# A change to a kernel

A Trainium2 kernel in raw Bass. Each change is traced through the code before it is run; then its result is given, and at the end why.

## The inputs

From the reference program:

~~~python
kernel_name = 'mk_vit_tower_d2_tok_img1024_r4_d17c4e'
~~~

The reference program's inputs, by name, type and shape:

~~~text
x: float32 [16, 3, 96, 96]
L0_tok_W: float32 [256, 768]
L0_tok_b: float32 [256]
L0_tok_cls_token: float32 [1, 1, 256]
L0_tok_pos_embed: float32 [1, 37, 256]
L0_attn_W_kv: float32 [256, 64]
L0_attn_g_kv: float32 [64]
L0_attn_W_kdec: float32 [64, 256]
L0_attn_W_vdec: float32 [64, 256]
L0_attn_W_q: float32 [256, 128]
L0_attn_W_qdec: float32 [128, 256]
L0_attn_W_krope: float32 [256, 512]
L0_attn_W_qrope: float32 [128, 512]
L0_attn_W_o: float32 [256, 256]
L0_ffn_shared_up: float32 [1, 256, 1024]
L0_ffn_shared_down: float32 [1, 1024, 256]
L0_ffn_routed_up: float32 [8, 256, 1024]
L0_ffn_routed_down: float32 [8, 1024, 256]
L0_ffn_router_w: float32 [256, 8]
L1_attn_w_in: float32 [256, 256]
L1_attn_w_x: float32 [256, 96]
L1_attn_w_dt: float32 [64, 256]
L1_attn_b_dt: float32 [256]
L1_attn_A_log: float32 [256, 16]
L1_attn_Dp: float32 [256]
L1_ffn_gate_weight: float32 [64, 256]
L1_ffn_e_bias: float32 [64]
L1_ffn_w1: float32 [64, 128, 256]
L1_ffn_w2: float32 [64, 256, 128]
L1_ffn_w3: float32 [64, 128, 256]
L1_ffn_shared_gate: float32 [256, 256]
L1_ffn_shared_up: float32 [256, 256]
L1_ffn_shared_down: float32 [256, 256]
~~~

## The kernel

This version passes the check below. Parts that the changes do not touch are left out, as marked.

~~~python
from contextlib import ExitStack
import numpy as np
import concourse.bass as bass
from concourse import mybir
F32 = mybir.dt.float32
BF16 = mybir.dt.bfloat16
ALU = mybir.AluOpType
ACT = mybir.ActivationFunctionType
AX = mybir.AxisListType
P = 128
B = 16
T = 37
NT = B * T
NTILE = -(-NT // P)
ROWS = [min(P, NT - P * t) for t in range(NTILE)]
NPAD = NTILE * P
HALF = NT // 2
D = 256
KP = 768 // P
LN_EPS = 1e-5
RMS_EPS = 1e-6
NH, HD, RD = 16, 16, 32
R_KV, R_Q = 64, 128
SCALE = float(HD + RD) ** -0.5
IMGS = 3
GR = IMGS * T
GROUPS = [(g * GR, min(GR, NT - g * GR)) for g in range(-(-NT // GR))]
NG = len(GROUPS)
MASKED = -1e30
SCR_ROPE = 16 * NT + NG * NH * 32 + 4 * NT + 2 * NT + 4 * P
SCR_CB = (10 + 1 + 1 + 1 + 1 + 1 + 4 + 4 + 6 + 2) * NT
# ... lines 32 to 35 left out
SHARED = SLOTS0
TS = 192
HS = TS // 2
ITEMS0 = (K0 * NT + (E0 - 1) * (TS - 1)) // TS
CHUNKS = -(-NT // TS)
assert ITEMS0 % SLOTS0 == 0
NS = 16
R_DT = 64
DT_MIN, DT_MAX = 0.001, 0.1
E1, F1 = 66, 128
NR1, NGRP, TOPG, TOPK = 64, 8, 4, 8
CAP = 256
SCALE1 = 2.5
SLOTS1 = 2
NI = 72
W1U = 2 * 2 * F1
W1C = W1U + D
REMOVED = -3e38
def vit_tower(nc, A, out):
    ctx = ExitStack()
    with ctx:
        def sb(name, shape, dt=F32):
            return ctx.enter_context(nc.sbuf_tensor(name, shape, dt))
        def sem(name):
            return ctx.enter_context(nc.semaphore(name))
        PS = ctx.enter_context(nc.psum_tensor("PS", [P, 8, 512], F32))
        h = sb("h", [P, NTILE, D])
        xn = sb("xn", [P, NTILE, D])
        xT = sb("xT", [P, 2, NPAD])
# ... lines 65 to 73 left out
        ones64 = sb("ones64", [R_KV, R_KV])
        before = sb("before", [P, 8, 8])
        cosT = sb("cosT", [P, T])
        sinT = sb("sinT", [P, T])
        sel = sb("sel", [3 * 32, NS, P], BF16)
# ... lines 79 to 84 left out
        w_x = sb("w_x", [P, 2, R_DT + 2 * NS])
        w_dt = sb("w_dt", [R_DT, D])
        b_dt = sb("b_dt", [P, 2])
        a_log = sb("a_log", [P, 2, NS])
        d_p = sb("d_p", [P, 2])
        rw0 = sb("rw0", [P, 2, 8])
        gw1 = sb("gw1", [P, 2, NR1])
        e_bias = sb("e_bias", [P, NR1])
        SCR = 22800
        scratch = sb("scratch", [P, SCR])
        def views(*shapes):
            at, out_ = 0, []
            for rows, shape in shapes:
                n = int(np.prod(shape))
                v = scratch[0:rows, at:at + n]
                if len(shape) > 1:
                    names = "abcd"[:len(shape)]
                    v = v.rearrange(f"p ({' '.join(names)}) -> p {' '.join(names)}",
                                    **{c: s for c, s in zip(names[1:], shape[1:])})
                out_.append(v)
                at += n
            assert at <= SCR, at
            return out_
# ... lines 108 to 131 left out
        by_expert = nc.dram_tensor("by_expert", (ITEMS0 + SLOTS0, 2, HS, D), F32, kind="Internal").ap()
        rows_by_expert = by_expert.rearrange("i j p d -> (i j p) d")
        zeros = sb("zeros", [P, D])
# ... lines 135 to 147 left out
        BEFORE_LAST = ITEMS0 + SLOTS0 + 1
# ... lines 149 to 156 left out
        rank = sb("rank", [P, NTILE, 8])
        BA = 4
        RING = 6
        (u, dt, dtu, spa, spb, bT, cT, dtl, inpT, rest, barA, hs, hc, du) = views(
            (P, (2, NT)), (P, (2, NT)), (P, (2, NT)), (P, (2, NT)), (P, (2, NT)),
            (NS, (NT,)), (NS, (NT,)), (R_DT, (NT,)), (NS, (NT,)), (96, (NT,)),
            (P, (BA, NT)), (P, (2, 2, NT)), (P, (RING, NT)), (P, (2, NT)))
        cb_sb = scratch[:, SCR_CB:SCR_CB + 2 * NT].rearrange("p (b n) -> p b n", b=2)
        inp3 = sb("inp3", [96, NT], BF16)
        c3 = sb("c3", [96, NT], BF16)
# ... lines 167 to 189 left out
        ITERS, COLS = NI, NI + 2
# ... lines 191 to 196 left out
        scan_in = sem("scan_in")
# ... lines 198 to 229 left out
        xeT_mm, xeT_ready = sem("xeT_mm"), sem("xeT_ready")
        yT_ready, yback_mm = sem("yT_ready"), sem("yback_mm")
        up_mm, gelu_done, y_mm, y_taken = sem("up_mm"), sem("gelu_done"), sem("y_mm"), sem("y_taken")
        u_mm, u_ready, dtl_mm, dtl_ready = sem("u_mm"), sem("u_ready"), sem("dtl_mm"), sem("dtl_ready")
        b_mm, b_ready, c_mm, c_ready = sem("b_mm"), sem("b_ready"), sem("c_mm"), sem("c_ready")
        dt_mm, sp_abs, sp_ln, sp_max = sem("dt_mm"), sem("sp_abs"), sem("sp_ln"), sem("sp_max")
        spexp_ready = sem("spexp_ready")
        dt_ready, dtu_ready, a_exp, a_ready = sem("dt_ready"), sem("dtu_ready"), sem("a_exp"), sem("a_ready")
        c3_ready, inp3_ready = sem("c3_ready"), sem("inp3_ready")
        g_mm, inp_ready, ring_ready, du_ready = sem("g_mm"), sem("inp_ready"), sem("ring_ready"), sem("du_ready")
        barA_ready, ib_mm, cb_mm, scanned = sem("barA_ready"), sem("ib_mm"), sem("cb_mm"), sem("scanned")
        cb_ready, hcp_ready, pair_ready, pair_used = (sem(n) for n in ("cb_ready", "hcp_ready", "pair_ready", "pair_used"))
# ... lines 242 to 250 left out
        YG = [(0, 1), (2, 3), (4,)]
        def spread_keys(copy, g, j):
            c0, rows = GROUPS[g]
            r = slice(32 * j, 32 * j + 32)
            return copy(keys[g % 2][r, :, j, 0:rows], qk[r, 1, :, :, c0:c0 + rows].rearrange("p m a n -> p (m a) n"))
        @block.sync
        def _(sp):
# ... lines 258 to 275 left out
                sp.dma_start(dst, A[name]).then_inc(route_in, 16)
            for dst, name in ((w_in[:, :, :], "w_in"), (w_x[:, :, :], "w_x"), (w_dt[:, :], "w_dt"),
                              (b_dt[:, :], "b_dt"), (a_log[:, :, :], "a_log"), (d_p[:, :], "d_p"),
                              (sel[:, :, :], "sel")):
                sp.dma_start(dst, A[name]).then_inc(scan_in, 16)
            sp.dma_start(w0dn[:, SHARED], A["w0dn"][0]).then_inc(dn_in[SHARED], 16)
            sp.wait_ge(rope_mm, 16)
# ... lines 283 to 285 left out
            for s in range(SLOTS0):
                sp.dma_start(rows_by_expert[s * part:(s + 1) * part].rearrange("(p r) d -> p r d", p=P),
                             zeros[:, :].unsqueeze(1).broadcast_to([P, part // P, D])).then_inc(y_out[s], 16)
            for s in range(2):
                sp.dma_start(w1s[:, s, 0:W1U], A["w1"][NR1 + s, :, 0:W1U]).then_inc(w1up_in[s], 16)
# ... lines 291 to 297 left out
            def store_item(k, s):
                sp.wait_ge(y_taken, k + (6 + 1))
                sp.dma_start(by_expert[k].rearrange("j p d -> p j d"),
                             ysb[:, s, :].rearrange("p (j d) -> p j d", j=2)).then_inc(y_out[s], 16)
# ... lines 302 to 333 left out
        def _(pool):
# ... lines 335 to 374 left out
            def fetch(k):
                for t in range(NTILE):
                    nc.gpsimd.indirect_dma_start(
                        yg[0:ROWS[t], k, t, :], None, rows_by_expert,
                        bass.IndirectOffsetOnAxis(ap=slots[0:ROWS[t], k, t:t + 1], axis=0)).then_inc(yg_in[k][t], 16)
            for s in range(SLOTS0):
                pool.wait_ge(y_out[s], before_last[s] * 16 + 16)
            pool.sem_inc(y_some_out, 1)
            pool.wait_ge(y_some_out, 1)
            fetch(1)
            for s in range(SLOTS0):
                pool.wait_ge(y_out[s], iters0 * 16 + 16)
            pool.sem_inc(y_all_out, 1)
            pool.wait_ge(y_all_out, 1)
            fetch(0)
            for n in range(NS):
                pool.wait_ge(cb_ready, n + 1)
                pool.wait_ge(scanned, 2 * n + 2)
                if n >= 3:
                    if n % 2:
                        pool.wait_ge(pair_ready, (n - 1) // 2)
                    else:
                        pool.wait_ge(pair_used, (n - 2) // 2)
                nc.gpsimd.tensor_tensor(hc[:, 3 + n % 3, :], hs[:, n % 2, 1, :], cb_sb[:, n % 2, :],
                                        ALU.mult).then_inc(hcp_ready, 1)
                if n % 2:
                    pool.wait_ge(hcp_ready, n + 1)
# ... lines 402 to 404 left out
        def _(act):
            steps = [0]
            def link(ins):
                steps[0] += 1
                ins.then_inc(act_step, 1)
                act.wait_ge(act_step, steps[0])
            def layernorm(l):
                act.wait_ge(var_ready, l + 1)
                nc.scalar.activation(std[:, :], mv[:, :, 1], ACT.Sqrt, bias=LN_EPS).then_inc(std_ready, 1)
                act.wait_ge(xT_mm, l + 1)
                nc.scalar.copy(xT[:, 1, :], PS[:, 2:4, :].rearrange("p b n -> p (b n)")[:, 0:NPAD]).then_inc(xT_hi, 1)
# ... lines 416 to 423 left out
            def keys_of(g):
                if g >= 2:
                    act.wait_ge(s_mm, 2 * g - 2)
                spread_keys(nc.scalar.copy, g, 0)
                spread_keys(nc.scalar.copy, g, 1).then_inc(keys_act, 1)
# ... lines 429 to 444 left out
            def exps(u):
                rows = GROUPS[u // 2][1]
                p = prob[0:rows, u % 3, :, 0:rows]
                act.wait_ge(s_shift, u + 1)
                nc.scalar.activation(p, p, ACT.Exp, scale=SCALE).then_inc(exp_ready, 1)
                if u % 2 and u // 2 + 2 < NG:
                    keys_of(u // 2 + 2)
# ... lines 452 to 486 left out
                        act.wait_ge(up_mm, i * (SLOTS0 * 4) + (FT0 + s * 4 + z + 1))
                        nc.scalar.activation(hT0[:, 2 * z:2 * z + 2, s * TS:(s + 1) * TS],
                                             PS[:, z, 0:2 * TS].rearrange("p (f n) -> p f n", f=2), ACT.Gelu).then_inc(gelu_done, 1)
            layernorm(2)
            act.wait_ge(scan_in, 7 * 16)
            nc.scalar.activation(a_neg[:, :, :], a_log[:, :, :], ACT.Exp).then_inc(a_exp, 1)
            act.wait_ge(u_mm, 2)
            nc.scalar.copy(u[:, 1, :].rearrange("p (b n) -> p b n", b=2), PS[:, 2:4, 0:HALF]).then_inc(u_ready, 1)
            act.wait_ge(dtl_mm, 1)
            nc.scalar.copy(dtl.rearrange("p (b n) -> p b n", b=2), PS[0:R_DT, 4:6, 0:HALF]).then_inc(dtl_ready, 1)
            for c in range(2):
                act.wait_ge(dt_mm, c + 1)
                nc.scalar.activation(spa[:, c, :].rearrange("p (b n) -> p b n", b=2), PS[:, 2 * c:2 * c + 2, 0:HALF], ACT.Abs,
                                     bias=b_dt[:, c:c + 1]).then_inc(sp_abs, 1)
            for c in range(2):
                act.wait_ge(sp_abs, c + 1)
                nc.scalar.activation(spa[:, c, :], spa[:, c, :], ACT.Exp, scale=-1.0).then_inc(spexp_ready, 1)
            act.wait_ge(spexp_ready, 2)
            for c in range(2):
                nc.scalar.activation(spa[:, c, :], spa[:, c, :], ACT.Ln, bias=1.0).then_inc(sp_ln, 1)
            act.wait_ge(b_mm, 1)
            nc.scalar.copy(bT.rearrange("p (b n) -> p b n", b=2), PS[0:NS, 6:8, 0:HALF]).then_inc(b_ready, 1)
            act.wait_ge(c_mm, 1)
            nc.scalar.copy(cT.rearrange("p (b n) -> p b n", b=2), PS[0:NS, 4:6, 0:HALF]).then_inc(c_ready, 1)
            act.wait_ge(a_ready, 1)
            act.wait_ge(ring_ready, 1)
            for n in range(NS):
# ... lines 514 to 519 left out
                    nc.scalar.activation(barA[:, k % BA, :].rearrange("p (b t) -> p b t", b=B)[:, :, 1:T],
                                         dt[:, c, :].rearrange("p (b t) -> p b t", b=B)[:, :, 1:T], ACT.Exp,
                                         scale=a_neg[:, c, n:n + 1]).then_inc(barA_ready, 1)
                act.wait_ge(cb_mm, n + 1)
                if n >= 2:
                    act.wait_ge(hc_ready, n - 1)
                    act.wait_ge(hcp_ready, n - 1)
                nc.scalar.copy(cb_sb[:, n % 2, :], PS[:, 5:7, :].rearrange("p b n -> p (b n)")[:, 0:NT]).then_inc(cb_ready, 1)
            layernorm(3)
            act.wait_ge(r1_mm, 1)
            nc.scalar.activation(scores[:, :, :].rearrange("p t e -> p (t e)"), PS[:, 7, 0:NTILE * NR1],
                                 ACT.Sigmoid).then_inc(sig_ready, 1)
            def silu_of(x):
                for n in range(2):
                    act.wait_ge(gu_mm, x * 2 + (n + 1))
                    nc.scalar.activation(silu_g[:, n, :], PS[:, 2 * n, 0:HALF], ACT.Silu).then_inc(silu_ready, 1)
# ... lines 536 to 543 left out
        def _(dve):
            steps = [0]
            def step(ins):
                steps[0] += 1
                ins.then_inc(dve_step, 1)
            def settle():
                dve.wait_ge(dve_step, steps[0])
            def link(ins):
                step(ins)
                settle()
            def layernorm(l, with_stats=False):
                for t in range(0 if with_stats else NTILE):
                    step(nc.vector.bn_stats(stats[:, t, :], h[:, t, :]))
                settle()
                for t in range(NTILE):
                    last = nc.vector.bn_aggr(mv[:, t, :], stats[:, t, :])
                last.then_inc(var_ready, 1)
                dve.wait_ge(std_ready, l + 1)
                link(nc.vector.reciprocal(rstd[:, :], std[:, :]))
                for t in range(NTILE):
                    nc.vector.tensor_scalar(xn[:, t, :], h[:, t, :], mv[:, t, 0:1], rstd[:, t:t + 1],
                                            ALU.subtract, ALU.mult).then_inc(xn_ready, 1)
                dve.wait_ge(xT_mm, l + 1)
                nc.vector.tensor_copy(xT[:, 0, :], PS[:, 0:2, :].rearrange("p b n -> p (b n)")[:, 0:NPAD]).then_inc(xT_lo, 1)
            def rank_of(score):
                sj = score.unsqueeze(2).broadcast_to([P, NTILE, 8, 8])
                se = score.unsqueeze(3).broadcast_to([P, NTILE, 8, 8])
                step(nc.vector.tensor_tensor(cmp_gt[:, :, :, :], sj, se, ALU.is_gt))
                link(nc.vector.tensor_tensor(cmp_eq[:, :, :, :], sj, se, ALU.is_equal))
                link(nc.vector.tensor_tensor(cmp_eq[:, :, :, :].rearrange("p t e j -> p t (e j)"),
                                             cmp_eq[:, :, :, :].rearrange("p t e j -> p t (e j)"),
                                             before[:, :, :].rearrange("p e j -> p (e j)").unsqueeze(1).broadcast_to([P, NTILE, 64]),
                                             ALU.mult))
                link(nc.vector.tensor_tensor(cmp_gt[:, :, :, :], cmp_gt[:, :, :, :], cmp_eq[:, :, :, :], ALU.add))
                link(nc.vector.tensor_reduce(rank[:, :, :], cmp_gt[:, :, :, :], AX.X, ALU.add))
            nc.vector.memset(zerosb[:, :], 0.0).then_inc(zerosb_ready, 1)
            step(nc.vector.memset(inp3[:, :], 0.0))
            step(nc.vector.memset(c3[:, :], 0.0))
            link(nc.vector.memset(h[:, NTILE - 1, :], 0.0))
            for t in range(NTILE):
# ... lines 584 to 595 left out
            def table(tab):
                return tab[:, :].unsqueeze(1).broadcast_to([P, 8, T])
# ... lines 598 to 608 left out
            def keys_of(g):
                if g >= 2:
                    dve.wait_ge(s_mm, 2 * g - 2)
                spread_keys(nc.vector.tensor_copy, g, 2)
                spread_keys(nc.vector.tensor_copy, g, 3).then_inc(keys_dve, 1)
# ... lines 614 to 618 left out
            def shift_scores(u):
# ... lines 620 to 622 left out
                S = PS[0:rows, 2 * x:2 * x + 2, 0:4 * GR].rearrange("p j (m n) -> p j m n", m=4)[:, :, :, 0:rows]
# ... lines 624 to 631 left out
            def sums(u):
                rows = GROUPS[u // 2][1]
                rs = rsum[0:rows, 8 * (u % 2):8 * (u % 2) + 8]
                dve.wait_ge(exp_ready, u + 1)
                if u >= 2:
                    dve.wait_ge(p_ready, u - 1)
                link(nc.vector.tensor_reduce(rs, prob[0:rows, u % 3, :, 0:rows], AX.X, ALU.add))
                nc.vector.reciprocal(rs, rs).then_inc(sums_ready, 1)
            def add_attention(t):
                dve.wait_ge(wo_mm, t + 1)
                nc.vector.tensor_tensor(h[0:ROWS[t], t, :], PS[0:ROWS[t], 6, 0:D], h[0:ROWS[t], t, :],
                                        ALU.add).then_inc(h_attn, 1)
                dve.wait_ge(h_attn, t + 1)
                step(nc.vector.bn_stats(stats[:, t, :], h[:, t, :]))
# ... lines 646 to 657 left out
            def over_e(v, n=8):
                return v[:, :].unsqueeze(2).broadcast_to([P, NTILE, n])
# ... lines 660 to 744 left out
            dve.wait_ge(a_exp, 1)
            nc.vector.tensor_scalar(a_neg[:, :, :], a_neg[:, :, :], -1.0, None, ALU.mult).then_inc(a_ready, 1)
            nc.vector.memset(barA.rearrange("p r (b t) -> p r b t", b=B)[:, :, :, 0:1], 0.0).then_inc(ring_ready, 1)
            dve.wait_ge(u_mm, 1)
            nc.vector.tensor_copy(u[:, 0, :].rearrange("p (b n) -> p b n", b=2), PS[:, 0:2, 0:HALF]).then_inc(u_ready, 1)
            def split3(parts, x):
                link(nc.vector.tensor_copy(parts[0:NS, :], x))
                link(nc.vector.tensor_tensor(rest[32:32 + NS, :], x, parts[0:NS, :], ALU.subtract))
                link(nc.vector.tensor_copy(parts[32:32 + NS, :], rest[32:32 + NS, :]))
                link(nc.vector.tensor_tensor(rest[64:64 + NS, :], rest[32:32 + NS, :], parts[32:32 + NS, :], ALU.subtract))
                return nc.vector.tensor_copy(parts[64:64 + NS, :], rest[64:64 + NS, :])
            for c in range(2):
                dve.wait_ge(sp_abs, c + 1)
                step(nc.vector.tensor_scalar(spb[:, c, :].rearrange("p (b n) -> p b n", b=2), PS[:, 2 * c:2 * c + 2, 0:HALF],
                                             b_dt[:, c:c + 1], 0.0, ALU.add, ALU.max))
            settle()
            nc.vector.tensor_scalar(spb, spb, DT_MAX - DT_MIN, DT_MIN, ALU.mult, ALU.add).then_inc(sp_max, 1)
            dve.wait_ge(u_ready, 2)
            for c in range(2):
                last = nc.vector.tensor_scalar(du[:, c, :], u[:, c, :], d_p[:, c:c + 1], None, ALU.mult)
            last.then_inc(du_ready, 1)
            dve.wait_ge(sp_max, 1)
            for c in range(2):
                dve.wait_ge(sp_ln, c + 1)
                nc.vector.scalar_tensor_tensor(dt[:, c, :], spa[:, c, :], DT_MAX - DT_MIN, spb[:, c, :], ALU.mult,
                                               ALU.add).then_inc(dt_ready, 1)
                dve.wait_ge(dt_ready, c + 1)
                nc.vector.tensor_tensor(dtu[:, c, :], dt[:, c, :], u[:, c, :], ALU.mult).then_inc(dtu_ready, 1)
            dve.wait_ge(c_ready, 1)
            split3(c3, cT).then_inc(c3_ready, 1)
            dve.wait_ge(g_mm, 1)
            dve.wait_ge(b_ready, 1)
            nc.vector.tensor_tensor(inpT.rearrange("p (b n) -> p b n", b=2), PS[0:NS, 6:8, 0:HALF],
                                    bT.rearrange("p (b n) -> p b n", b=2), ALU.mult).then_inc(inp_ready, 1)
            dve.wait_ge(inp_ready, 1)
            split3(inp3, inpT).then_inc(inp3_ready, 1)
            IB = PS[:, 3:5, :].rearrange("p b n -> p (b n)")[:, 0:NT]
            for n in range(NS):
                dve.wait_ge(ib_mm, n + 1)
                for c in range(2):
                    k = 2 * n + c
                    dve.wait_ge(barA_ready, k + 1)
                    if n >= 2:
                        dve.wait_ge((hc_ready, hcp_ready)[c], n - 1)
                    nc.vector.tensor_tensor_scan(hs[:, n % 2, c, :], barA[:, k % BA, :], IB, 0.0, ALU.mult, ALU.add).then_inc(scanned, 1)
                dve.wait_ge(cb_ready, n + 1)
                dve.wait_ge(scanned, 2 * n + 1)
# ... lines 792 to 800 left out
            def hidden(x, slot, halves=(0, 1)):
                for n in halves:
                    dve.wait_ge(silu_ready, x * 2 + (n + 1))
                    nc.vector.tensor_tensor(hT1[:, slot, n * HALF:(n + 1) * HALF], silu_g[:, n, :], PS[:, 2 * n + 1, 0:HALF],
                                            ALU.mult).then_inc(hT_ready, 1)
# ... lines 806 to 886 left out
        def _(pe):
            mm = nc.tensor.matmul
            def keep_busy(bank, n):
                for _ in range(n):
                    mm(PS[:, bank, :], zerosb[:, 0:P], zerosb[:, :], start=True, stop=True)
            def transpose_xn(l):
                if l == 0:
                    pe.wait_ge(ident_in, 16)
                for t in range(NTILE):
                    pe.wait_ge(xn_ready, NTILE * l + t + 1)
                    for c in range(2):
                        last = nc.tensor.transpose(PS[:, 2 * c + t // 4, (t % 4) * P:(t % 4 + 1) * P],
                                                   xn[:, t, c * P:(c + 1) * P], ident[:, :])
                last.then_inc(xT_mm, 1)
                pe.wait_ge(xT_lo, l + 1)
                pe.wait_ge(xT_hi, l + 1)
            def half(n):
                return slice(n * HALF, (n + 1) * HALF)
# ... lines 905 to 957 left out
            def scores_of(u):
# ... lines 959 to 965 left out
                for m in (2 * x, 2 * x + 1):
                    S = PS[0:rows, m, 0:4 * GR].rearrange("p (j n) -> p j n", j=4)[:, :, 0:rows]
# ... lines 968 to 971 left out
            def transpose_p(u):
                rows = GROUPS[u // 2][1]
                pe.wait_ge(p_ready, u + 1)
                for q in range(2):
                    k = 2 * u + q
                    if k >= 2:
                        pe.wait_ge(pt_ready, k - 1)
                    for y in range(4):
                        last = nc.tensor.transpose(PS[0:rows, 4 + k % 2, y * GR:y * GR + rows], prob[0:rows, u % 3, 4 * q + y, 0:rows],
                                                   ident[0:rows, 0:rows])
                    last.then_inc(pt_mm, 1)
            def times_v(u):
                g, x = divmod(u, 2)
                rows = GROUPS[g][1]
                if x == 0 and g:
                    pe.wait_ge(o_ready, g)
                pe.wait_ge(pt_ready, 2 * u + 2)
                for y in range(8):
                    m, j = 2 * x + y // 4, y % 4
                    last = mm(PS[32 * j:32 * j + 32, 7, m * GR:m * GR + rows], vpad[0:rows, g, 8 * x + y, :],
                              probT[0:rows, x, y, 0:rows], start=True, stop=True)
                last.then_inc(pv_mm, 1)
            def wait_busily(u):
                pe.wait_ge(s_shift, u + 2)
                keep_busy(0, 7)
            def project_out(t):
                pe.wait_ge(o_ready, t + 2)
                if t:
                    pe.wait_ge(h_attn, t)
                for m in range(4):
                    last = mm(PS[0:ROWS[t], 6, 0:D], OT[:, m, t * P:t * P + ROWS[t]], wo[:, m, :], start=m == 0, stop=m == 3)
                last.then_inc(wo_mm, 1)
# ... lines 1004 to 1045 left out
            def transpose_item(s):
                for j in range(2):
                    for c in range(2):
                        last = nc.tensor.transpose(PS[:, 7, c * TS + j * HS:c * TS + (j + 1) * HS],
                                                   xe[:, s, j * D + c * P:j * D + (c + 1) * P], ident[0:HS, 0:HS])
                last.then_inc(xeT_mm, 1)
# ... lines 1052 to 1055 left out
            with pe.Fori(0, iters0) as i:
                for s in range(SLOTS0):
# ... lines 1058 to 1067 left out
                    for c in range(2):
# ... lines 1069 to 1073 left out
                        last.then_inc(y_mm, 1)
                    pe.wait_ge(xe_in[1 - s], i * 16 + (16 if s == 0 else 32))
                    transpose_item(1 - s)
                    for c in range(2):
                        pe.wait_ge(yT_ready, i * (SLOTS0 * 2) + (2 * s + c + 1))
                        for j in range(2):
                            last = nc.tensor.transpose(PS[0:HS, 6, j * D + c * P:j * D + (c + 1) * P],
                                                       yT[:, c, j * HS:(j + 1) * HS], ident[:, :])
                    last.then_inc(yback_mm, 1)
            pe.wait_ge(yg_in[0][0], 16)
            keep_busy(7, 14)
            transpose_xn(2)
            pe.wait_ge(scan_in, 7 * 16)
            for c in range(2):
                for n in range(2):
                    for k in range(2):
                        last = mm(PS[:, 2 * c + n, 0:HALF], w_in[:, k, c * P:(c + 1) * P], xT[:, k, half(n)], start=k == 0, stop=k == 1)
                last.then_inc(u_mm, 1)
            keep_busy(7, 4)
            pe.wait_ge(u_ready, 2)
            def project(bank, rows, w, done):
                for n in range(2):
                    for k in range(2):
                        last = mm(PS[0:rows, bank + n, 0:HALF], w_x[:, k, w:w + rows], u[:, k, half(n)], start=k == 0, stop=k == 1)
                last.then_inc(done, 1)
            project(4, R_DT, 0, dtl_mm)
            keep_busy(7, 3)
            pe.wait_ge(dtl_ready, 1)
            for c in range(2):
                for n in range(2):
                    last = mm(PS[:, 2 * c + n, 0:HALF], w_dt[:, c * P:(c + 1) * P], dtl[:, half(n)], start=True, stop=True)
                last.then_inc(dt_mm, 1)
            project(6, NS, R_DT, b_mm)
            project(4, NS, R_DT + NS, c_mm)
            pe.wait_ge(b_ready, 1)
            pe.wait_ge(a_ready, 1)
            for k in range(2):
                pe.wait_ge(dtu_ready, k + 1)
                for n in range(2):
                    last = mm(PS[0:NS, 6 + n, 0:HALF], a_neg[:, k, :], dtu[:, k, half(n)], start=k == 0, stop=k == 1)
            last.then_inc(g_mm, 1)
            for bank in range(3):
                mm(PS[:, bank, :], zerosb[:, 0:P], zerosb[:, :], start=True, stop=False, skip_group_check=True)
            pe.wait_ge(du_ready, 1)
            def add_to_y(src, c):
                for t in range(NTILE):
                    last = mm(PS[0:ROWS[t], t // 2, (t % 2) * D + c * P:(t % 2) * D + (c + 1) * P],
                              src[:, t * P:t * P + ROWS[t]], ident[:, :], start=False, stop=False, skip_group_check=True)
                return last
            def broadcast(bank, row, n, done):
                mm(PS[:, bank, 0:512], sel[:, n, :], row[:, 0:512], start=True, stop=True)
                mm(PS[:, bank + 1, 0:NT - 512], sel[:, n, :], row[:, 512:NT], start=True, stop=True).then_inc(done, 1)
            def add_products(n):
                pe.wait_ge(hc_ready, n + 1)
                add_to_y(hc[:, n % 3, :], 0).then_inc(hc_used, 1)
                if n % 2:
                    pe.wait_ge(pair_ready, (n + 1) // 2)
                    add_to_y(hc[:, 3 + n % 3, :], 1).then_inc(pair_used, 1)
            for c in range(2):
                add_to_y(du[:, c, :], c)
            pe.wait_ge(c3_ready, 1)
            pe.wait_ge(inp3_ready, 1)
            for n in range(NS):
                if n:
                    pe.wait_ge(scanned, 2 * n)
                broadcast(3, inp3, n, ib_mm)
                if n:
                    pe.wait_ge(cb_ready, n)
                broadcast(5, c3, n, cb_mm)
                if n >= 2:
                    add_products(n - 2)
            add_products(NS - 2)
            add_products(NS - 1)
# ... lines 1147 to 1155 left out
            def expert_up(s, halves=(0, 1)):
                for n in halves:
                    for j in range(2):
                        for c in range(2):
                            w = (2 * j + c) * F1
                            last = mm(PS[:, 2 * n + j, 0:HALF], w1s[:, s, w:w + F1], xT[:, c, half(n)], start=c == 0, stop=c == 1)
                    last.then_inc(gu_mm, 1)
            def expert_down(s, x, grps=(0, 1, 2)):
                for grp in grps:
                    tiles = YG[grp]
                    pe.wait_ge(hT_ready, x * 2 + (1 if grp == 0 else 2))
                    pe.wait_ge(y1_taken, x * 3 + (grp + 1))
                    for t in tiles:
                        last = mm(PS[0:ROWS[t], 4 + grp, (t % 2) * D:(t % 2 + 1) * D],
                                  hT1[:, s, t * P:t * P + ROWS[t]], w1s[:, s, 4 * F1:4 * F1 + D], start=True, stop=True)
                    last.then_inc(y1_mm, 1)
# ... lines 1172 to 1208 left out
SCHEDULE = []
# ... lines 1210 to 1221 left out
ROPE_ORDER = [(w, m) for m in range(4) for w in range(2)]
def shape_constants():
# ... lines 1224 to 1234 left out
    cosT, sinT = np.ones((P, T), f), np.zeros((P, T), f)
    for j in range(4):
        cosT[32 * j + 16:32 * j + 32] = np.cos(fr).T
        sinT[32 * j + 16:32 * j + 32] = np.sin(fr).T
    sel = np.zeros((3, 32, NS, P), bf)
    sel[:, np.arange(NS), np.arange(NS)] = 1
    sel = sel.reshape(96, NS, P)
    before = np.broadcast_to(np.tril(np.ones((8, 8), f), -1), (P, 8, 8))
    valid = (np.arange(NPAD) < NT).astype(f).reshape(NTILE, P).T
    e = np.arange(NR1, dtype=f)
    return dict(validb=valid.astype(bf), upto=np.triu(np.ones((NR1, NR1), f)).astype(bf),
                place=np.ascontiguousarray(np.broadcast_to(np.arange(1, NI + 1, dtype=f), (NR1, NI))),
                numbers=np.stack([e, e + 1, np.ones(NR1, f)], 1),
                rowsel=rowsel, ident=np.eye(P, dtype=f), identb=np.eye(P, dtype=f).astype(bf),
                onesb=np.ones((P, P), bf), upperb=np.triu(np.ones((P, P), f), 1).astype(bf),
                maskb=np.ascontiguousarray(np.broadcast_to(np.where(ok, 0.0, MASKED).astype(f)[:, None, :], (GR, 4, GR))).astype(bf),
                ones64=np.full((R_KV, R_KV), 1.0 / R_KV, f), cosT=cosT, sinT=sinT, sel=sel,
                before=np.ascontiguousarray(before))
def rows_first(w, k=P):
    return w.reshape(w.shape[0] // k, k, w.shape[1]).transpose(1, 0, 2)
def head_quads(w, width, parts):
    o = np.zeros((w.shape[0], 4, 4, 32), w.dtype)
    w4 = w.reshape(w.shape[0], 4, 4, width)
    for (a, b), at in parts:
        o[:, :, :, at:at + b - a] = w4[:, :, :, a:b]
    return o.reshape(w.shape[0], 4, 128)
def kernel(**inputs):
    import concourse.bacc as bacc
    from concourse.bass_utils import run_bass_kernel_spmd
    I = {k: np.asarray(v) for k, v in inputs.items()}
# ... lines 1265 to 1290 left out
    a["w0up"] = up.reshape(E0, 2, P, F0).transpose(0, 2, 1, 3)
    a["w0dn"] = dn.reshape(E0, FT0, P, D).transpose(0, 2, 1, 3)
    a["w_in"] = rows_first(I["L1_attn_w_in"])
    a["w_x"] = rows_first(I["L1_attn_w_x"])
    a["w_dt"] = I["L1_attn_w_dt"]
    a["b_dt"] = I["L1_attn_b_dt"].reshape(2, P).T
    a["a_log"] = rows_first(I["L1_attn_A_log"])
# ... lines 1298 to 1304 left out
    def gated(w):
        return w.transpose(0, 2, 1).reshape(E1, 2, P, F1).transpose(0, 2, 1, 3).reshape(E1, P, 2 * F1)
# ... lines 1307 to 1310 left out
    for name, v in a.items():
        v = np.ascontiguousarray(v)
        arrays[f"in_{name}"] = v
        aps[name] = nc.dram_tensor(f"in_{name}", v.shape, mybir.dt.from_np(v.dtype), kind="ExternalInput").ap()
    out = nc.dram_tensor("out_0", (NT, D), F32, kind="ExternalOutput").ap()
# ... lines 1316 to 1319 left out
~~~

## The check

Each version is built for the chip and then run in the instruction-level simulator with its race detector on. The run must end, and the outputs must be finite and agree with the reference within bounds. A version can fail by a data race, a semaphore race, a deadlock, NaN or inf, wrong values, a read of memory that it has not written, or a refusal by the build. The simulator fills memory that was never written with NaN and refuses most reads of bytes that still belong to an earlier tile.

## Change 1, to the kernel above

~~~diff
--- before.py
+++ after.py
@@ -85,6 +85,12 @@
         w_x = sb("w_x", [P, 2, R_DT + 2 * NS])
         w_dt = sb("w_dt", [R_DT, D])
         b_dt = sb("b_dt", [P, 2])
+        w_inT = sb("w_inT", [P, 2, D])
+        sel_f = sb("sel_f", [NS, 2, P])
+        BC = 48
+        dtlow_w = sb("dtlow_w", [R_DT, D])
+        dt_w = sb("dt_w", [P, 2, D])
+        bc_w = sb("bc_w", [P, 2, BC])
         a_log = sb("a_log", [P, 2, NS])
         d_p = sb("d_p", [P, 2])
         rw0 = sb("rw0", [P, 2, 8])
@@ -157,9 +163,9 @@
         rank = sb("rank", [P, NTILE, 8])
         BA = 4
         RING = 6
-        (u, dt, dtu, spa, spb, bT, cT, dtl, inpT, rest, barA, hs, hc, du) = views(
+        (u, dt, dtu, spa, spb, bT, cT, inpT, rest, barA, hs, hc, du) = views(
             (P, (2, NT)), (P, (2, NT)), (P, (2, NT)), (P, (2, NT)), (P, (2, NT)),
-            (NS, (NT,)), (NS, (NT,)), (R_DT, (NT,)), (NS, (NT,)), (96, (NT,)),
+            (NS, (NT,)), (NS, (NT,)), (NS, (NT,)), (96, (NT,)),
             (P, (BA, NT)), (P, (2, 2, NT)), (P, (RING, NT)), (P, (2, NT)))
         cb_sb = scratch[:, SCR_CB:SCR_CB + 2 * NT].rearrange("p (b n) -> p b n", b=2)
         inp3 = sb("inp3", [96, NT], BF16)
@@ -230,12 +236,16 @@
         xeT_mm, xeT_ready = sem("xeT_mm"), sem("xeT_ready")
         yT_ready, yback_mm = sem("yT_ready"), sem("yback_mm")
         up_mm, gelu_done, y_mm, y_taken = sem("up_mm"), sem("gelu_done"), sem("y_mm"), sem("y_taken")
-        u_mm, u_ready, dtl_mm, dtl_ready = sem("u_mm"), sem("u_ready"), sem("dtl_mm"), sem("dtl_ready")
-        b_mm, b_ready, c_mm, c_ready = sem("b_mm"), sem("b_ready"), sem("c_mm"), sem("c_ready")
+        u_mm, u_ready = sem("u_mm"), sem("u_ready")
+        dtlow_mm, dtlow_ready, fused_mm, fused_ready = (
+            sem(n) for n in ("dtlow_mm", "dtlow_ready", "fused_mm", "fused_ready"))
+        bcw_zero = sem("bcw_zero")
+        bc_mm, b_ready, c_ready = sem("bc_mm"), sem("b_ready"), sem("c_ready")
+        c_part, c_rest, inp_part, inp_rest = (sem(n) for n in ("c_part", "c_rest", "inp_part", "inp_rest"))
+        sp_taken = sem("sp_taken")
         dt_mm, sp_abs, sp_ln, sp_max = sem("dt_mm"), sem("sp_abs"), sem("sp_ln"), sem("sp_max")
         spexp_ready = sem("spexp_ready")
         dt_ready, dtu_ready, a_exp, a_ready = sem("dt_ready"), sem("dtu_ready"), sem("a_exp"), sem("a_ready")
-        c3_ready, inp3_ready = sem("c3_ready"), sem("inp3_ready")
         g_mm, inp_ready, ring_ready, du_ready = sem("g_mm"), sem("inp_ready"), sem("ring_ready"), sem("du_ready")
         barA_ready, ib_mm, cb_mm, scanned = sem("barA_ready"), sem("ib_mm"), sem("cb_mm"), sem("scanned")
         cb_ready, hcp_ready, pair_ready, pair_used = (sem(n) for n in ("cb_ready", "hcp_ready", "pair_ready", "pair_used"))
@@ -276,7 +286,7 @@
                 sp.dma_start(dst, A[name]).then_inc(route_in, 16)
             for dst, name in ((w_in[:, :, :], "w_in"), (w_x[:, :, :], "w_x"), (w_dt[:, :], "w_dt"),
                               (b_dt[:, :], "b_dt"), (a_log[:, :, :], "a_log"), (d_p[:, :], "d_p"),
-                              (sel[:, :, :], "sel")):
+                              (sel[:, :, :], "sel"), (w_inT[:, :, :], "w_inT"), (sel_f[:, :, :], "sel_f")):
                 sp.dma_start(dst, A[name]).then_inc(scan_in, 16)
             sp.dma_start(w0dn[:, SHARED], A["w0dn"][0]).then_inc(dn_in[SHARED], 16)
             sp.wait_ge(rope_mm, 16)
@@ -387,6 +397,16 @@
             pool.sem_inc(y_all_out, 1)
             pool.wait_ge(y_all_out, 1)
             fetch(0)
+            pool.wait_ge(c_part, 1)
+            nc.gpsimd.tensor_tensor(rest[32:32 + NS, :], cT, c3[0:NS, :], ALU.subtract).then_inc(c_rest, 1)
+            pool.wait_ge(c_part, 2)
+            nc.gpsimd.tensor_tensor(rest[64:64 + NS, :], rest[32:32 + NS, :], c3[32:32 + NS, :], ALU.subtract).then_inc(c_rest, 1)
+            pool.wait_ge(inp_part, 1)
+            pool.wait_ge(c_rest, 2)
+            nc.gpsimd.tensor_tensor(rest[32:32 + NS, :], inpT, inp3[0:NS, :], ALU.subtract).then_inc(inp_rest, 1)
+            pool.wait_ge(c_part, 3)
+            pool.wait_ge(inp_part, 2)
+            nc.gpsimd.tensor_tensor(rest[64:64 + NS, :], rest[32:32 + NS, :], inp3[32:32 + NS, :], ALU.subtract).then_inc(inp_rest, 1)
             for n in range(NS):
                 pool.wait_ge(cb_ready, n + 1)
                 pool.wait_ge(scanned, 2 * n + 2)
@@ -487,16 +507,22 @@
                         act.wait_ge(up_mm, i * (SLOTS0 * 4) + (FT0 + s * 4 + z + 1))
                         nc.scalar.activation(hT0[:, 2 * z:2 * z + 2, s * TS:(s + 1) * TS],
                                              PS[:, z, 0:2 * TS].rearrange("p (f n) -> p f n", f=2), ACT.Gelu).then_inc(gelu_done, 1)
+            act.wait_ge(dtlow_mm, 1)
+            nc.scalar.copy(dtlow_w[:, :], PS[0:R_DT, 4, 0:D]).then_inc(dtlow_ready, 1)
+            act.wait_ge(fused_mm, 1)
+            act.wait_ge(bcw_zero, 1)
+            for w in range(2):
+                last = nc.scalar.copy(bc_w[:, :, 32 * w:32 * w + NS],
+                                      PS[:, 5, 0:4 * NS].rearrange("p (k w n) -> p k w n", k=2, w=2)[:, :, w, :])
+            last.then_inc(fused_ready, 1)
+            act.wait_ge(fused_mm, 2)
+            nc.scalar.copy(dt_w[:, :, :].rearrange("p k n -> p (k n)"), PS[:, 0, :]).then_inc(fused_ready, 1)
             layernorm(2)
-            act.wait_ge(scan_in, 7 * 16)
+            act.wait_ge(scan_in, 9 * 16)
             nc.scalar.activation(a_neg[:, :, :], a_log[:, :, :], ACT.Exp).then_inc(a_exp, 1)
-            act.wait_ge(u_mm, 2)
-            nc.scalar.copy(u[:, 1, :].rearrange("p (b n) -> p b n", b=2), PS[:, 2:4, 0:HALF]).then_inc(u_ready, 1)
-            act.wait_ge(dtl_mm, 1)
-            nc.scalar.copy(dtl.rearrange("p (b n) -> p b n", b=2), PS[0:R_DT, 4:6, 0:HALF]).then_inc(dtl_ready, 1)
             for c in range(2):
                 act.wait_ge(dt_mm, c + 1)
-                nc.scalar.activation(spa[:, c, :].rearrange("p (b n) -> p b n", b=2), PS[:, 2 * c:2 * c + 2, 0:HALF], ACT.Abs,
+                nc.scalar.activation(spa[:, c, :].rearrange("p (b n) -> p b n", b=2), PS[:, 4 + 2 * c:6 + 2 * c, 0:HALF], ACT.Abs,
                                      bias=b_dt[:, c:c + 1]).then_inc(sp_abs, 1)
             for c in range(2):
                 act.wait_ge(sp_abs, c + 1)
@@ -504,10 +530,11 @@
             act.wait_ge(spexp_ready, 2)
             for c in range(2):
                 nc.scalar.activation(spa[:, c, :], spa[:, c, :], ACT.Ln, bias=1.0).then_inc(sp_ln, 1)
-            act.wait_ge(b_mm, 1)
-            nc.scalar.copy(bT.rearrange("p (b n) -> p b n", b=2), PS[0:NS, 6:8, 0:HALF]).then_inc(b_ready, 1)
-            act.wait_ge(c_mm, 1)
-            nc.scalar.copy(cT.rearrange("p (b n) -> p b n", b=2), PS[0:NS, 4:6, 0:HALF]).then_inc(c_ready, 1)
+            act.wait_ge(bc_mm, 1)
+            nc.scalar.copy(bT.rearrange("p (b n) -> p b n", b=2), PS[0:NS, 4:6, 0:HALF]).then_inc(b_ready, 1)
+            nc.scalar.copy(cT.rearrange("p (b n) -> p b n", b=2), PS[32:32 + NS, 4:6, 0:HALF]).then_inc(c_ready, 1)
+            act.wait_ge(c_ready, 1)
+            nc.scalar.copy(c3[0:NS, :], cT).then_inc(c_part, 1)
             act.wait_ge(a_ready, 1)
             act.wait_ge(ring_ready, 1)
             for n in range(NS):
@@ -520,11 +547,24 @@
                     nc.scalar.activation(barA[:, k % BA, :].rearrange("p (b t) -> p b t", b=B)[:, :, 1:T],
                                          dt[:, c, :].rearrange("p (b t) -> p b t", b=B)[:, :, 1:T], ACT.Exp,
                                          scale=a_neg[:, c, n:n + 1]).then_inc(barA_ready, 1)
+                if n == 0:
+                    act.wait_ge(c_rest, 1)
+                    nc.scalar.copy(c3[32:32 + NS, :], rest[32:32 + NS, :]).then_inc(c_part, 1)
+                    act.wait_ge(inp_ready, 1)
+                    nc.scalar.copy(inp3[0:NS, :], inpT).then_inc(inp_part, 1)
+                    act.wait_ge(c_rest, 2)
+                    nc.scalar.copy(c3[64:64 + NS, :], rest[64:64 + NS, :]).then_inc(c_part, 1)
+                if n == 1:
+                    act.wait_ge(inp_rest, 1)
+                    nc.scalar.copy(inp3[32:32 + NS, :], rest[32:32 + NS, :]).then_inc(inp_part, 1)
                 act.wait_ge(cb_mm, n + 1)
                 if n >= 2:
                     act.wait_ge(hc_ready, n - 1)
                     act.wait_ge(hcp_ready, n - 1)
                 nc.scalar.copy(cb_sb[:, n % 2, :], PS[:, 5:7, :].rearrange("p b n -> p (b n)")[:, 0:NT]).then_inc(cb_ready, 1)
+                if n == 1:
+                    act.wait_ge(inp_rest, 2)
+                    nc.scalar.copy(inp3[64:64 + NS, :], rest[64:64 + NS, :]).then_inc(inp_part, 1)
             layernorm(3)
             act.wait_ge(r1_mm, 1)
             nc.scalar.activation(scores[:, :, :].rearrange("p t e -> p (t e)"), PS[:, 7, 0:NTILE * NR1],
@@ -577,6 +617,7 @@
                 link(nc.vector.tensor_tensor(cmp_gt[:, :, :, :], cmp_gt[:, :, :, :], cmp_eq[:, :, :, :], ALU.add))
                 link(nc.vector.tensor_reduce(rank[:, :, :], cmp_gt[:, :, :, :], AX.X, ALU.add))
             nc.vector.memset(zerosb[:, :], 0.0).then_inc(zerosb_ready, 1)
+            nc.vector.memset(bc_w[:, :, :], 0.0).then_inc(bcw_zero, 1)
             step(nc.vector.memset(inp3[:, :], 0.0))
             step(nc.vector.memset(c3[:, :], 0.0))
             link(nc.vector.memset(h[:, NTILE - 1, :], 0.0))
@@ -745,39 +786,30 @@
             dve.wait_ge(a_exp, 1)
             nc.vector.tensor_scalar(a_neg[:, :, :], a_neg[:, :, :], -1.0, None, ALU.mult).then_inc(a_ready, 1)
             nc.vector.memset(barA.rearrange("p r (b t) -> p r b t", b=B)[:, :, :, 0:1], 0.0).then_inc(ring_ready, 1)
-            dve.wait_ge(u_mm, 1)
-            nc.vector.tensor_copy(u[:, 0, :].rearrange("p (b n) -> p b n", b=2), PS[:, 0:2, 0:HALF]).then_inc(u_ready, 1)
-            def split3(parts, x):
-                link(nc.vector.tensor_copy(parts[0:NS, :], x))
-                link(nc.vector.tensor_tensor(rest[32:32 + NS, :], x, parts[0:NS, :], ALU.subtract))
-                link(nc.vector.tensor_copy(parts[32:32 + NS, :], rest[32:32 + NS, :]))
-                link(nc.vector.tensor_tensor(rest[64:64 + NS, :], rest[32:32 + NS, :], parts[32:32 + NS, :], ALU.subtract))
-                return nc.vector.tensor_copy(parts[64:64 + NS, :], rest[64:64 + NS, :])
             for c in range(2):
                 dve.wait_ge(sp_abs, c + 1)
-                step(nc.vector.tensor_scalar(spb[:, c, :].rearrange("p (b n) -> p b n", b=2), PS[:, 2 * c:2 * c + 2, 0:HALF],
-                                             b_dt[:, c:c + 1], 0.0, ALU.add, ALU.max))
-            settle()
+                nc.vector.tensor_scalar(spb[:, c, :].rearrange("p (b n) -> p b n", b=2), PS[:, 4 + 2 * c:6 + 2 * c, 0:HALF],
+                                        b_dt[:, c:c + 1], 0.0, ALU.add, ALU.max).then_inc(sp_taken, 1)
+            dve.wait_ge(sp_taken, 2)
             nc.vector.tensor_scalar(spb, spb, DT_MAX - DT_MIN, DT_MIN, ALU.mult, ALU.add).then_inc(sp_max, 1)
-            dve.wait_ge(u_ready, 2)
             for c in range(2):
-                last = nc.vector.tensor_scalar(du[:, c, :], u[:, c, :], d_p[:, c:c + 1], None, ALU.mult)
-            last.then_inc(du_ready, 1)
+                dve.wait_ge(u_mm, c + 1)
+                nc.vector.tensor_copy(u[:, c, :].rearrange("p (b n) -> p b n", b=2), PS[:, 2 * c:2 * c + 2, 0:HALF]).then_inc(u_ready, 1)
             dve.wait_ge(sp_max, 1)
             for c in range(2):
                 dve.wait_ge(sp_ln, c + 1)
                 nc.vector.scalar_tensor_tensor(dt[:, c, :], spa[:, c, :], DT_MAX - DT_MIN, spb[:, c, :], ALU.mult,
                                                ALU.add).then_inc(dt_ready, 1)
                 dve.wait_ge(dt_ready, c + 1)
+                dve.wait_ge(u_ready, c + 1)
                 nc.vector.tensor_tensor(dtu[:, c, :], dt[:, c, :], u[:, c, :], ALU.mult).then_inc(dtu_ready, 1)
-            dve.wait_ge(c_ready, 1)
-            split3(c3, cT).then_inc(c3_ready, 1)
+            for c in range(2):
+                last = nc.vector.tensor_scalar(du[:, c, :], u[:, c, :], d_p[:, c:c + 1], None, ALU.mult)
+            last.then_inc(du_ready, 1)
             dve.wait_ge(g_mm, 1)
             dve.wait_ge(b_ready, 1)
             nc.vector.tensor_tensor(inpT.rearrange("p (b n) -> p b n", b=2), PS[0:NS, 6:8, 0:HALF],
                                     bT.rearrange("p (b n) -> p b n", b=2), ALU.mult).then_inc(inp_ready, 1)
-            dve.wait_ge(inp_ready, 1)
-            split3(inp3, inpT).then_inc(inp3_ready, 1)
             IB = PS[:, 3:5, :].rearrange("p b n -> p (b n)")[:, 0:NT]
             for n in range(NS):
                 dve.wait_ge(ib_mm, n + 1)
@@ -1080,66 +1112,83 @@
                             last = nc.tensor.transpose(PS[0:HS, 6, j * D + c * P:j * D + (c + 1) * P],
                                                        yT[:, c, j * HS:(j + 1) * HS], ident[:, :])
                     last.then_inc(yback_mm, 1)
+            pe.wait_ge(scan_in, 9 * 16)
+            for e in range(2):
+                last = mm(PS[0:R_DT, 4, 0:D], w_x[:, e, 0:R_DT], w_inT[:, e, :], start=e == 0, stop=e == 1)
+            last.then_inc(dtlow_mm, 1)
+            for k in range(2):
+                for e in range(2):
+                    last = mm(PS[:, 5, k * 2 * NS:(k + 1) * 2 * NS], w_inT[:, e, k * P:(k + 1) * P], w_x[:, e, R_DT:R_DT + 2 * NS],
+                              start=e == 0, stop=e == 1)
+            last.then_inc(fused_mm, 1)
+            pe.wait_ge(dtlow_ready, 1)
+            for k in range(2):
+                last = mm(PS[:, 0, k * D:(k + 1) * D], dtlow_w[:, k * P:(k + 1) * P], w_dt[:, :], start=True, stop=True)
+            last.then_inc(fused_mm, 1)
             pe.wait_ge(yg_in[0][0], 16)
             keep_busy(7, 14)
+            pe.wait_ge(fused_ready, 2)
             transpose_xn(2)
-            pe.wait_ge(scan_in, 7 * 16)
+            for c in range(2):
+                for n in range(2):
+                    for k in range(2):
+                        last = mm(PS[:, 4 + 2 * c + n, 0:HALF], dt_w[:, k, c * P:(c + 1) * P], xT[:, k, half(n)],
+                                  start=k == 0, stop=k == 1)
+                last.then_inc(dt_mm, 1)
             for c in range(2):
                 for n in range(2):
                     for k in range(2):
                         last = mm(PS[:, 2 * c + n, 0:HALF], w_in[:, k, c * P:(c + 1) * P], xT[:, k, half(n)], start=k == 0, stop=k == 1)
                 last.then_inc(u_mm, 1)
-            keep_busy(7, 4)
-            pe.wait_ge(u_ready, 2)
-            def project(bank, rows, w, done):
-                for n in range(2):
-                    for k in range(2):
-                        last = mm(PS[0:rows, bank + n, 0:HALF], w_x[:, k, w:w + rows], u[:, k, half(n)], start=k == 0, stop=k == 1)
-                last.then_inc(done, 1)
-            project(4, R_DT, 0, dtl_mm)
-            keep_busy(7, 3)
-            pe.wait_ge(dtl_ready, 1)
-            for c in range(2):
-                for n in range(2):
-                    last = mm(PS[:, 2 * c + n, 0:HALF], w_dt[:, c * P:(c + 1) * P], dtl[:, half(n)], start=True, stop=True)
-                last.then_inc(dt_mm, 1)
-            project(6, NS, R_DT, b_mm)
-            project(4, NS, R_DT + NS, c_mm)
-            pe.wait_ge(b_ready, 1)
+            pe.wait_ge(sp_taken, 1)
+            for n in range(2):
+                for k in range(2):
+                    last = mm(PS[0:BC, 4 + n, 0:HALF], bc_w[:, k, :], xT[:, k, half(n)], start=k == 0, stop=k == 1)
+            last.then_inc(bc_mm, 1)
+            pe.wait_ge(sp_taken, 2)
             pe.wait_ge(a_ready, 1)
             for k in range(2):
                 pe.wait_ge(dtu_ready, k + 1)
                 for n in range(2):
                     last = mm(PS[0:NS, 6 + n, 0:HALF], a_neg[:, k, :], dtu[:, k, half(n)], start=k == 0, stop=k == 1)
             last.then_inc(g_mm, 1)
+            pe.wait_ge(u_ready, 2)
             for bank in range(3):
                 mm(PS[:, bank, :], zerosb[:, 0:P], zerosb[:, :], start=True, stop=False, skip_group_check=True)
-            pe.wait_ge(du_ready, 1)
             def add_to_y(src, c):
                 for t in range(NTILE):
                     last = mm(PS[0:ROWS[t], t // 2, (t % 2) * D + c * P:(t % 2) * D + (c + 1) * P],
                               src[:, t * P:t * P + ROWS[t]], ident[:, :], start=False, stop=False, skip_group_check=True)
                 return last
-            def broadcast(bank, row, n, done):
-                mm(PS[:, bank, 0:512], sel[:, n, :], row[:, 0:512], start=True, stop=True)
-                mm(PS[:, bank + 1, 0:NT - 512], sel[:, n, :], row[:, 512:NT], start=True, stop=True).then_inc(done, 1)
+            def broadcast(bank, row, n, done, row_of=sel):
+                mm(PS[:, bank, 0:512], row_of[:, n, :], row[:, 0:512], start=True, stop=True)
+                mm(PS[:, bank + 1, 0:NT - 512], row_of[:, n, :], row[:, 512:NT], start=True, stop=True).then_inc(done, 1)
             def add_products(n):
                 pe.wait_ge(hc_ready, n + 1)
                 add_to_y(hc[:, n % 3, :], 0).then_inc(hc_used, 1)
                 if n % 2:
                     pe.wait_ge(pair_ready, (n + 1) // 2)
                     add_to_y(hc[:, 3 + n % 3, :], 1).then_inc(pair_used, 1)
-            for c in range(2):
-                add_to_y(du[:, c, :], c)
-            pe.wait_ge(c3_ready, 1)
-            pe.wait_ge(inp3_ready, 1)
             for n in range(NS):
                 if n:
                     pe.wait_ge(scanned, 2 * n)
-                broadcast(3, inp3, n, ib_mm)
+                if n < 2:
+                    pe.wait_ge(inp_ready, 1)
+                    if n == 0:
+                        pe.wait_ge(c_ready, 1)
+                    broadcast(3, inpT, n, ib_mm, sel_f)
+                else:
+                    pe.wait_ge(inp_part, 3)
+                    broadcast(3, inp3, n, ib_mm)
                 if n:
                     pe.wait_ge(cb_ready, n)
+                else:
+                    pe.wait_ge(c_part, 3)
                 broadcast(5, c3, n, cb_mm)
+                if n == 0:
+                    pe.wait_ge(du_ready, 1)
+                    for c in range(2):
+                        add_to_y(du[:, c, :], c)
                 if n >= 2:
                     add_products(n - 2)
             add_products(NS - 2)
@@ -1236,6 +1285,8 @@
     for j in range(4):
         cosT[32 * j + 16:32 * j + 32] = np.cos(fr).T
         sinT[32 * j + 16:32 * j + 32] = np.sin(fr).T
+    sel_f = np.zeros((NS, 2, P), f)
+    sel_f[[0, 1], [0, 1]] = 1
     sel = np.zeros((3, 32, NS, P), bf)
     sel[:, np.arange(NS), np.arange(NS)] = 1
     sel = sel.reshape(96, NS, P)
@@ -1248,7 +1299,7 @@
                 rowsel=rowsel, ident=np.eye(P, dtype=f), identb=np.eye(P, dtype=f).astype(bf),
                 onesb=np.ones((P, P), bf), upperb=np.triu(np.ones((P, P), f), 1).astype(bf),
                 maskb=np.ascontiguousarray(np.broadcast_to(np.where(ok, 0.0, MASKED).astype(f)[:, None, :], (GR, 4, GR))).astype(bf),
-                ones64=np.full((R_KV, R_KV), 1.0 / R_KV, f), cosT=cosT, sinT=sinT, sel=sel,
+                ones64=np.full((R_KV, R_KV), 1.0 / R_KV, f), cosT=cosT, sinT=sinT, sel=sel, sel_f=sel_f,
                 before=np.ascontiguousarray(before))
 def rows_first(w, k=P):
     return w.reshape(w.shape[0] // k, k, w.shape[1]).transpose(1, 0, 2)
@@ -1291,6 +1342,7 @@
     a["w0up"] = up.reshape(E0, 2, P, F0).transpose(0, 2, 1, 3)
     a["w0dn"] = dn.reshape(E0, FT0, P, D).transpose(0, 2, 1, 3)
     a["w_in"] = rows_first(I["L1_attn_w_in"])
+    a["w_inT"] = rows_first(I["L1_attn_w_in"].T)
     a["w_x"] = rows_first(I["L1_attn_w_x"])
     a["w_dt"] = I["L1_attn_w_dt"]
     a["b_dt"] = I["L1_attn_b_dt"].reshape(2, P).T
~~~

### Trace

1. The hunks, in order.
- New SBUF tensors `w_inT`, `sel_f`, `dtlow_w`, `dt_w`, `bc_w` (BC=48).
- `dtl` leaves `views`; `inpT` through `du` move down by NT.
- Six semaphores go, eleven come.
- `scan_in` counts 9 DMAs.
- Pool: four subtractions into `rest`; `c_rest`, `inp_rest`.
- ACT: copies out of banks 4, 5, 0; Abs reads banks 4-7; the `u` and `dtl` copies go.
- ACT: `bT`, `cT` from banks 4:6; first `c3` part.
- ACT loop: five more split copies at n=0,1.
- DVE: memset of `bc_w`.
- DVE: `spb` from banks 4-7, both `u` copies, `du` later, `split3` removed.
- PE: fused weights, dt into banks 4-7, u into 0-3, bc into 4-5, fp32 broadcast for n<2, `du` added at n=0.
- Host: `sel_f`, `w_inT`.

2. Space and layout. Is `cb_sb` hit by the shift? The views now total 10+1+1+1+1+4+4+6+2 = 30·NT. `SCR_CB` stays 31·NT, so one NT lies unused and nothing overlaps. SBUF grows by 2048+1024+1024+2048+384 = 6528 bytes per partition. The other allocations and scratch views are left out, so no total can be formed.

3. `scan_in`. Nine DMAs give 144, and both ACT and PE wait `9 * 16`, the full count. The DMAs are issued before `sp.wait_ge(rope_mm, 16)`, so PE's earlier wait can be met. DVE reads `d_p` and `b_dt` after `a_exp`, which follows ACT's wait.

4. Do the fused weights equal the old chain? u = w_inᵀ·x.
- `dtlow_w[r,d]` = Σe `w_x[e,r]`·`w_inT[e,d]`, shape [64,256].
- `dt_w[d,j]` = Σr `dtlow_w[r,d]`·`w_dt[r,j]`. Block k sits at bank 0 columns k·256, matching `"p k n -> p (k n)"`.
- Bank 5 column k·32+w·16+n holds B for w=0 and C for w=1, matching `(k w n)`. B lands in `bc_w` columns 0:16, C in 32:48; 16:32 stay zero.
- The bc output therefore has B on partitions 0:16 and C on 32:48, where the ACT copies read.

Does `start` at k=1 in bank 5 spoil k=0? The Trainium skill, "PSUM — Partial Sum Buffer", states that a first matmul clears bits, not data. Group k=0 is finished by then, so its sums remain.

5. Early PSUM writes after the expert loop. Bank 0 was read by Gelu (`PS[:, z, ...]`). PE writes it after `pe.wait_ge(dtlow_ready, 1)`, raised by the ACT copy queued behind all Gelus on a strict FIFO queue. The loop's down-projection banks are left out; the printed `pe.wait_ge(yT_ready, ...)` covers every evacuation of the last trip before banks 4 and 5 are written. ACT reads bank 4 while PE writes 5, and 5 while PE writes 0: different banks. `transpose_xn(2)` overwrites bank 0 only after `pe.wait_ge(fused_ready, 2)`, which also guards the reads of `bc_w` and `dt_w`. The memset precedes the `bc_w` copies through `act.wait_ge(bcw_zero, 1)`.

6. Banks 4-7 in sequence.
- c=0: PE writes 4,5 (`dt_mm`=1); ACT Abs; DVE reads after `sp_abs`≥1, so the two readers never meet.
- c=1: the same on 6,7.
- bc overwrites 4,5 after `sp_taken`≥1, which covers both readers. g overwrites 6,7 after `sp_taken`≥2.
- `broadcast(3, ...)` at n=0 writes bank 4, read by both ACT copies: `inp_ready` follows `b_ready`, and `pe.wait_ge(c_ready, 1)` covers the other.
- `broadcast(5, ...)` writes 5,6: bank 6's reader is DVE's `inpT` product, done at `inp_ready`.

7. Banks 0-3. The u matmuls follow `xT_lo`/`xT_hi`. DVE copies 0:2 at `u_mm`=1 while PE writes 2,3. The removed `pe.wait_ge(u_ready, 2)` returns before the zeroing matmuls, and covers bank 3 too. `dtu` gains `dve.wait_ge(u_ready, c + 1)`; `du` comes after c=1. `add_to_y(du...)` keeps its `du_ready` wait and accumulates with `start=False` in banks 0-2, where no broadcast issues a start.

8. The split chain, by hand.
- ACT `c3[0:16]`=cT after `c_ready`; c_part=1.
- Pool `rest[32:48]`=cT−c3; c_rest=1.
- ACT `c3[32:48]`; c_part=2.
- Pool `rest[64:80]`; c_rest=2.
- ACT `inp3[0:16]` after `inp_ready`; inp_part=1. Then `c3[64:80]` after c_rest≥2; c_part=3.
- Pool rewrites `rest[32:48]`. ACT's read ended at c_part=2, Pool's own read at `pool.wait_ge(c_rest, 2)`. inp_rest=1.
- ACT at n=1 `inp3[32:48]`; inp_part=2.
- Pool rewrites `rest[64:80]` after `c_part`≥3; inp_rest=2.
- ACT `inp3[64:80]`; inp_part=3.

The Trainium skill, "GPSIMD Engine Reference", warns that consecutive Pool instructions are no barrier between cores. Each Pool-to-Pool dependence here passes a semaphore: c_part 2, c_rest 2, inp_part 2. Every new semaphore has a single incrementing engine. The gaps in `c3`/`inp3` keep the early memset zeros.

9. Can the chain cycle? PE n=0 needs c_part=3, issued by ACT before `act.wait_ge(cb_mm, 1)`. ACT n=1 needs inp_rest=1, which depends only on n=0 work. `cb_mm`=2 needs `scanned`≥2 and `cb_ready`≥1, neither of which waits for Pool's last two subtractions. Pool's fourth op needs inp_part=2, issued before that wait. PE n=2 needs inp_part=3 and `scanned`≥4; DVE waits on `hcp_ready` only from n=2. ACT n=2 needs `hcp_ready`≥1, from Pool n=0, reached after its four ops. At n=15 `inp_part`≥3 is long met. ACT's `barA` waits and the tail of DVE's loop are left out; the printed waits form no cycle.

10. Operands. `sel_f[:, n, :]` is [16,128] with row n all ones; `inpT[:, 0:512]` is [16,512]; both fp32 from partition 0, one bank per output. The Pool ops touch SBUF only, and both inputs start on one partition (0,0 or 32,32), all starts being multiples of 32. They mix fp32 with bf16 and write 32 partitions above their inputs; the Trainium skill does not say whether the build accepts that on GpSimd, so this stays open. How `sel_f` reaches `A` is left out.

11. Weighing. No printed line yields a certain fault. Open risks, in order met: a build refusal over the shifted Pool operands or 6528 more bytes; then a race on banks 4/5 from unprinted loop lines. The riskiest new access is Pool's second write of `rest[32:48]`, closed by `pool.wait_ge(c_rest, 2)` with the earlier `c_part`≥2. The version is expected to pass.

Verdict before the run: it passes the check (chance of passing: 72 in 100).

### Result

The version failed with a data race.

~~~text
RaceCondition: Serialization hazard (Pool instruction with Q7 core 0 reading SBUF partitions 32-47 then Pool instruction with Q7 core 2 reading SBUF partitions 32-47): the earlier instruction is Pool instruction #70 and engine Pool is only synchronized with Pool instructions through #69 when the current instruction issues; two Q7 cores both reading, or both writing, the same 16 SBUF partitions at the same time can corrupt data and hang the Pool engine (seen on trn2 hardware). Make the Pool engine wait for the earlier instruction's completion before it issues the current one.
Earlier instruction:
I-638 :  PL TensorTensor wait:S[inp_part]>=2 out=[dt.float32@scratch_set+1466896:[[22800, 16], [1, 592]]] in=[dt.float32@scratch_set+737296:[[22800, 16], [1, 592]], dt.bfloat16@inp3_set+18944:[[592, 16], [1, 592]]] op=AluOpType.subtract  update:S[inp_rest]++1
Current instruction:
I-641 :  PL TensorTensor wait:S[scanned]>=2 out=[dt.float32@scratch_set+14800:[[22800, 128], [1, 592]]] in=[dt.float32@scratch_set+11248:[[22800, 128], [1, 592]], dt.float32@scratch_set+18352:[[22800, 128], [1, 592]]] op=AluOpType.mult  update:S[hcp_ready]++1
~~~

## Trying a fix

The message pairs Pool instruction #70, I-638, with I-641. I-638 is the fourth new subtraction, with inputs `rest[32:32 + NS, :]` and `inp3[32:32 + NS, :]`. Q7 cores count from the operand's start partition, so core 0 reads partitions 32-47. I-641 is the 128-partition product of `hs` and `cb_sb` at n=0, where core 2 reads 32-47. Its waits, `cb_ready` ≥ 1 and `scanned` ≥ 2, do not count #70. `inp_part` ≥ 2 follows only `inp_rest` = 1, hence "through #69". The added fourth subtraction, with no completion wait before the loop, sets it off. A repair must make Pool wait for `inp_rest` = 2. Once before the loop suffices: later products start at partition 0, and the four subtractions are already separated by `c_part` 2, `c_rest` 2 and `inp_part` 2.

~~~diff
--- before.py
+++ after.py
@@ -408,4 +408,5 @@
             pool.wait_ge(inp_part, 2)
             nc.gpsimd.tensor_tensor(rest[64:64 + NS, :], rest[32:32 + NS, :], inp3[32:32 + NS, :], ALU.subtract).then_inc(inp_rest, 1)
+            pool.wait_ge(inp_rest, 2)
             for n in range(NS):
                 pool.wait_ge(cb_ready, n + 1)
~~~

The two Pool increments of `inp_rest` make exactly 2, so the new wait returns when the fourth subtraction has completed, and the product then issues with #70 finished. It also separates that subtraction's write of partitions 64-79 from the product's core 4. No cycle arises, because the fourth subtraction needs only `c_part` 3 and `inp_part` 2, both raised before ACT waits for `cb_mm` 2. The remaining risk is a later fault hidden by this one, perhaps resting on left-out lines. Chance of passing: 87 in 100.

The patched version passed the check.

The run confirms that with `pool.wait_ge(inp_rest, 2)` the reported pair no longer races and that no later fault was hidden behind it; the patched version was not run on a chip. The patch cures the fault and keeps the whole change. It gives up only the overlap of the fourth subtraction with the n=0 product. The try's "must make Pool wait for `inp_rest` = 2" is too strong: any wait before the n=0 product that implies the fourth subtraction's completion would do.

## Why change 1 failed

The rule comes from the message: two Q7 cores reading, or both writing, the same 16 partitions at once is a hazard, even where the bytes differ. The Trainium skill, "GPSIMD Engine Reference", states that a core starts the next instruction once its own share is done, which permits the overlap. Before the change, `split3` ran on DVE. The message reports corruption and hangs on trn2.

The trace in hindsight. Step 8 stopped too early: "Each Pool-to-Pool dependence here passes a semaphore: c_part 2, c_rest 2, inp_part 2." That holds among the four subtractions, but the step cited the warning on Q7 cores and then tested only data dependences, as if Pool instructions on different bytes could overlap freely. It never looked at the last subtraction's successor on Pool. The printed code shows the gap: in the failing version `inp_rest`≥2 is awaited only by ACT.

Step 9 passed the spot ("from Pool n=0, reached after its four ops") but asked only whether the waits form a cycle. Step 10 saw that the Pool ops "write 32 partitions above their inputs" but asked only about a build refusal; that risk did not arise, and the patched version keeps those operands.

Step 5 overstates `yT_ready`: it covers the `yT` evacuations, not the final transposes into bank 6. Step 11's bank 4/5 race is not the reported pair. Its "No printed line yields a certain fault" is false by the message's rule, and its "riskiest new access", the second write of `rest[32:48]`, was guarded, while the unguarded place was after the fourth subtraction.

To carry over. When a change adds GpSimd compute instructions with an operand that starts at another partition than those of their neighbours on the Pool queue, check each against the Pool instructions before and after it, the old loop included. Where different cores both read, or both write, the same 16 partitions, the later instruction needs a wait that implies the earlier one's completion, or an explicit drain of Pool between the two, even where the two share no bytes.
